# Routed-expert stage: gate/up tail padded to full 128-wide chunks, last expert's down projection re-split, gpsimd drains added

A Trainium2 kernel in raw Bass, reviewed for correctness before it was run.

## The reference

~~~python
import numpy as np
import jax
import jax.numpy as jnp
def _softmax(x, axis=-1):
    return jax.nn.softmax(x, axis=axis)
def _gelu(x):
    return jax.nn.gelu(x, approximate=True)
def _silu(x):
    return jax.nn.silu(x)
def _sigmoid(x):
    return jax.nn.sigmoid(x)
def _layernorm(x, axis=-1, eps=1e-05):
    m = jnp.mean(x, axis=axis, keepdims=True)
    v = jnp.var(x, axis=axis, keepdims=True)
    return (x - m) / jnp.sqrt(v + eps)
def _scatter_add(tgt, idx, src, axis=0):
    return tgt.at[idx].add(src)
def _segment_sum(src, seg, n):
    return jax.ops.segment_sum(src, seg, n)
kernel_name = 'mk_flamingo_gated_d1_seqx_r4_724227'
def setup_inputs(seed: int=0):
    np.random.seed(seed)
    _w = jnp.asarray
    def _rec_inputs():
        import jax
        import jax.numpy as jnp
        _rk = jax.random.key(seed)
        x = -0.000125 + 0.9999 * jax.random.normal(jax.random.fold_in(_rk, 1), (4, 512, 512), jnp.float32)
        _lenS = 512 - jax.random.randint(jax.random.fold_in(_rk, 7), (4,), 0, max(1, 512 // 4) + 1, jnp.int32)
        _lenS2 = 512 - jax.random.randint(jax.random.fold_in(_rk, 8), (4,), 0, max(1, 512 // 4) + 1, jnp.int32)
        itok_BxS_13_99985 = jax.random.randint(jax.random.fold_in(_rk, 11), (4, 512), 13, 99986, jnp.int32)
        _ctx_2048P = jax.random.normal(jax.random.fold_in(_rk, 12), (4, 16, 512), jnp.float32)
        _ctx_2048c = jax.random.dirichlet(jax.random.fold_in(_rk, 512), 0.3 * jnp.ones((16,), jnp.float32), (4, 512))
        _ctx_2048t = jnp.einsum('bsk,bkd->bsd', _ctx_2048c, _ctx_2048P)
        _ctx_2048t = _ctx_2048t * jax.lax.rsqrt(jnp.mean(jnp.square(_ctx_2048t)) + 1e-12) * 0.953939
        ctx_2048 = 6.82029e-06 + 0.0200006 * (_ctx_2048t + 0.3 * jax.random.normal(jax.random.fold_in(_rk, 612), (4, 512, 512), jnp.float32))
        _g = jax.random.normal(jax.random.fold_in(_rk, 9001), (2, 1), jnp.float32)
        _g = jnp.sign(_g) * jnp.maximum(jnp.abs(_g), 1.0) + (_g == 0) * 1.0
        g_xattn = _g[0]
        g_ffn = _g[1]
        return (x, itok_BxS_13_99985, ctx_2048, g_xattn, g_ffn)
    x, itok_BxS_13_99985, ctx_2048, g_xattn, g_ffn = _rec_inputs()
    def _L0_xattn_setup():
        import jax, jax.numpy as jnp
        import numpy as np
        B, S, D = (4, 1024, 512)
        E = 4
        F = 2048 // E
        VOCAB = 25000
        key = jax.random.key(seed)
        k1, k2, k3, k4, k5 = jax.random.split(key, 5)
        hidden_states = jax.random.normal(k1, (B, S, D), dtype=jnp.float32)
        token_ids = jax.random.randint(k2, (B, S), 0, VOCAB, dtype=jnp.int64)
        Wg = jax.random.normal(k3, (E, F, D), dtype=jnp.float32) * 0.02
        Wu = jax.random.normal(k4, (E, F, D), dtype=jnp.float32) * 0.02
        Wd = jax.random.normal(k5, (E, D, F), dtype=jnp.float32) * 0.02
        return {'hidden_states': hidden_states, 'token_ids': token_ids, 'Wg': Wg, 'Wu': Wu, 'Wd': Wd}
    _L0_xattn_all = _L0_xattn_setup()
    _L0_xattn_in = {k: v for k, v in _L0_xattn_all.items() if k in ()}
    del _L0_xattn_all
    def _L0_ffn_setup():
        import jax, jax.numpy as jnp
        import numpy as np
        E = 16
        K = 2
        D = 512
        I = 352
        CAP = 256
        VOCAB = 32320
        key = jax.random.key(seed)
        ks = jax.random.split(key, 11)
        B, S = (4, 256)
        sd = 1.0 / np.sqrt(D)
        si = 1.0 / np.sqrt(I)
        return {'x': jax.random.normal(ks[0], (B, S, D), jnp.float32), 'input_ids': jax.random.randint(ks[1], (B, S), 0, VOCAB, dtype=jnp.int64), 'gate_w': jax.random.normal(ks[2], (E, D), jnp.float32) * sd, 'gate_b': jax.random.normal(ks[3], (E,), jnp.float32) * 0.01, 'W1': jax.random.normal(ks[4], (E, I, D), jnp.float32) * sd, 'W3': jax.random.normal(ks[5], (E, I, D), jnp.float32) * sd, 'W2': jax.random.normal(ks[6], (E, D, I), jnp.float32) * si, 'Ws1': jax.random.normal(ks[7], (I, D), jnp.float32) * sd, 'Ws3': jax.random.normal(ks[8], (I, D), jnp.float32) * sd, 'Ws2': jax.random.normal(ks[9], (D, I), jnp.float32) * si}
    _L0_ffn_all = _L0_ffn_setup()
    _L0_ffn_in = {k: v for k, v in _L0_ffn_all.items() if k in ('input_ids', 'gate_w', 'gate_b', 'W1', 'W3', 'W2', 'Ws1', 'Ws3', 'Ws2')}
    del _L0_ffn_all
    return {'x': x, 'itok_BxS_13_99985': itok_BxS_13_99985, 'ctx_2048': ctx_2048, 'g_xattn': g_xattn, 'g_ffn': g_ffn, 'L0_ffn_input_ids': _L0_ffn_in['input_ids'], 'L0_ffn_gate_w': _L0_ffn_in['gate_w'], 'L0_ffn_gate_b': _L0_ffn_in['gate_b'], 'L0_ffn_W1': _L0_ffn_in['W1'], 'L0_ffn_W3': _L0_ffn_in['W3'], 'L0_ffn_W2': _L0_ffn_in['W2'], 'L0_ffn_Ws1': _L0_ffn_in['Ws1'], 'L0_ffn_Ws3': _L0_ffn_in['Ws3'], 'L0_ffn_Ws2': _L0_ffn_in['Ws2']}
def reference(x, itok_BxS_13_99985, ctx_2048, g_xattn, g_ffn, L0_ffn_input_ids, L0_ffn_gate_w, L0_ffn_gate_b, L0_ffn_W1, L0_ffn_W3, L0_ffn_W2, L0_ffn_Ws1, L0_ffn_Ws3, L0_ffn_Ws2):
    import jax
    import jax.numpy as jnp
    def _L0_xattn_ref(hidden_states, token_ids, Wg, Wu, Wd):
        import jax, jax.numpy as jnp
        import numpy as np
        B, S, D = (4, 1024, 512)
        E = 4
        F = 2048 // E
        VOCAB = 25000
        tokens_per_expert = VOCAB // E
        tid = jnp.clip(token_ids, 0, VOCAB - 1)
        expert_ids = jnp.minimum(tid // tokens_per_expert, E - 1)
        out = jnp.zeros_like(hidden_states)
        for e in range(E):
            g = jax.nn.silu(jnp.einsum('bsd,fd->bsf', hidden_states, Wg[e]))
            u = jnp.einsum('bsd,fd->bsf', hidden_states, Wu[e])
            y = jnp.einsum('bsf,df->bsd', g * u, Wd[e])
            out = jnp.where((expert_ids == e)[..., None], y, out)
        return out
    def _L0_ffn_ref(x, input_ids, gate_w, gate_b, W1, W3, W2, Ws1, Ws3, Ws2):
        import jax, jax.numpy as jnp
        import numpy as np
        E = 16
        K = 2
        D = 512
        I = 352
        CAP = 256
        VOCAB = 32320
        shape = x.shape
        xt = x.reshape(-1, D)
        T = xt.shape[0]
        logits = xt.astype(jnp.float32) @ gate_w.astype(jnp.float32).T
        scores = jnp.sqrt(jax.nn.softplus(logits))
        _, idx = jax.lax.top_k(scores + gate_b, K)
        w = jnp.take_along_axis(scores, idx, axis=1)
        w = w / jnp.sum(w, axis=1, keepdims=True)
        e = idx.reshape(-1)
        onehot = jax.nn.one_hot(e, E, dtype=jnp.int32)
        pos = jnp.sum(onehot * (jnp.cumsum(onehot, axis=0) - 1), axis=1)
        valid = pos < CAP
        posc = jnp.where(valid, pos, 0)
        x_pairs = jnp.repeat(xt, K, axis=0)
        x_pairs = jnp.where(valid[:, None], x_pairs, 0.0)
        buf = jnp.zeros((E, CAP, D), xt.dtype).at[e, posc].add(x_pairs)
        g = jnp.einsum('ecd,eid->eci', buf, W1).astype(jnp.float32)
        u = jnp.einsum('ecd,eid->eci', buf, W3).astype(jnp.float32)
        h = (jax.nn.silu(g) * u).astype(xt.dtype)
        out = jnp.einsum('eci,edi->ecd', h, W2)
        y_pairs = out[e, posc] * (w.reshape(-1) * valid)[:, None]
        y = y_pairs.reshape(T, K, D).sum(axis=1)
        gs = jax.nn.silu((xt @ Ws1.T).astype(jnp.float32))
        us = (xt @ Ws3.T).astype(jnp.float32)
        shared = (gs * us).astype(xt.dtype) @ Ws2.T
        return (y + shared).astype(x.dtype).reshape(shape)
    x = x + jnp.tanh(g_xattn[0]) * _L0_xattn_ref(_layernorm(x, axis=-1), itok_BxS_13_99985, ctx_2048, ctx_2048, ctx_2048)
    x = x + jnp.tanh(g_ffn[0]) * _L0_ffn_ref(_layernorm(x, axis=-1), L0_ffn_input_ids, L0_ffn_gate_w, L0_ffn_gate_b, L0_ffn_W1, L0_ffn_W3, L0_ffn_W2, L0_ffn_Ws1, L0_ffn_Ws3, L0_ffn_Ws2)
    return x
_drawn_inputs = setup_inputs
def setup_inputs(seed=0):
    import zlib
    import numpy as np
    out = dict(_drawn_inputs(seed))
    spreads = {}
    factors = {}
    for name, (base, spread) in spreads.items():
        noise = np.random.default_rng([zlib.crc32(name.encode()), seed]).standard_normal(out[name].shape)
        drawn = base * np.exp(spread * noise) if base else spread * noise
        out[name] = jnp.asarray(drawn.astype(out[name].dtype))
    for name, factor in factors.items():
        out[name] = (out[name] * factor).astype(out[name].dtype)
    return out
~~~

## The kernel before

This version passed the check below.

Parts that the change does not touch are left out, as marked.

~~~python
import math
import numpy as np
import concourse.bass as bass
from concourse import mybir
from contextlib import ExitStack
F32 = mybir.dt.float32
F32R = mybir.dt.float32r
BF16 = mybir.dt.bfloat16
I32 = mybir.dt.int32
ALU = mybir.AluOpType
ACT = mybir.ActivationFunctionType
AX = mybir.AxisListType
P = 128
TOK, D = 2048, 512
KD = D // P
NJ = TOK // P
E1, VOCAB1 = 4, 25000
NT = NJ + E1 - 1
E2, CAP = 16, 256
I_MLP = 352
NI = 3
IP = NI * P
LOG0 = I_MLP - 2 * P
TB = 4
NB = NJ // TB
BT = TB * P
NA = CAP // P
NQ = E2 * NA
EPS = 1e-5
PAD = TOK
C_TRI, C_LOW, C_ONE, C_IOTA = 0, P, 2 * P, 3 * P
C_TOKP, C_TOKJ = 4 * P, 4 * P + NJ
C_ID = C_TOKJ + NJ
C_KEEP = C_ID + P
C_EM = C_KEEP + E2 * NJ
C_SPARE = C_EM + E2
C_RANK = C_SPARE + NQ
C_END = C_RANK + NJ
# ... lines 39 to 52 left out
def gated_layer(nc, x, ids, ctx_t, gates, w13, w2, gate_b, const, out):
    stack = ExitStack()
    with stack:
        def sb(name, shape, dt=F32):
            return stack.enter_context(nc.sbuf_tensor(name, shape, dt))
        def sem(name):
            return stack.enter_context(nc.semaphore(name))
        halves_of_out = out.rearrange("t (h d) -> (t h) d", h=2)
        padded = nc.dram_tensor("padded", (NT * P, D), F32).ap()
        logit_rows = nc.dram_tensor("logit_rows", (TOK, E2), F32).ap()
        PC = KD * IP
        assert PC == NI * D
        SW = 3 * PC
        CX = E1 * KD * D
        slot0 = sb("slot0", [P, 2 * SW], F32R)
        arena = sb("arena", [P, 2 * CX + 4 * KD * P], F32R)
        SLOT = [(slot0[:, 0:SW], slot0[:, SW:2 * SW]),
                (arena[:, 0:SW], arena[:, SW:2 * SW])]
        ctx_hi, ctx_lo = arena[:, 0:CX], arena[:, CX:2 * CX]
        hT = [arena[:, 2 * CX + n * KD * P:2 * CX + (n + 1) * KD * P] for n in range(2)]
        gT = [arena[:, 2 * CX + (2 + n) * KD * P:2 * CX + (3 + n) * KD * P] for n in range(2)]
        bl0 = sb("bl0", [P, 2 * KD * BT], F32R)
        BLK = 2 * KD * BT
        A_H2 = (NB - 1) * BLK
        A_H01 = A_H2 + NB * 2 * BT
        assert A_H2 >= 2 * SW and A_H01 + 4 * BT <= arena.shape[1]
        def halves(ap, n):
            v = ap.rearrange("p (h k n) -> p h k n", h=2, k=KD)
            return v[:, 0], v[:, 1]
        bl = [halves(bl0[:, :], BT)] + [halves(arena[:, b * BLK:(b + 1) * BLK], BT) for b in range(NB - 1)]
        hid2 = arena[:, A_H2:A_H01].rearrange("p (b m n) -> p b m n", b=NB, m=2)
        hid01 = [ap.rearrange("p (m n) -> p m n", m=2)
                 for ap in (arena[:, A_H01:A_H01 + 4 * BT], bl0[:, BLK // 2:BLK])]
        def hidden_of(b, c, m):
            return hid2[:, b, m, :] if c == 2 else hid01[b % 2][:, m, c * BT:(c + 1) * BT]
        REST = I_MLP - P
        WIDTH = [P, REST - P]
        H0 = CAP
        gl = halves(bl0[:, 0:BLK // 2], CAP)
        hid = arena[:, A_H2:A_H2 + 4 * NI * CAP].rearrange("p (r m n) -> p r m n", r=2, m=2)
        raw = sb("raw", [P, 3, PC])
        raw_flat = raw[:, :, :].rearrange("p a b -> p (a b)")
        cst = sb("cst", [P, C_END])
        ident, tri, ones = cst[:, C_ID:C_ID + P], cst[:, C_TRI:C_TRI + P], cst[:, C_ONE:C_ONE + P]
        low_tri = cst[:, C_LOW:C_LOW + P]
        iota = cst[:, C_IOTA:C_IOTA + P]
        tok_part = [cst[:, c:c + NJ] for c in (C_TOKP, C_TOKJ)]
        gate_in = sb("gate_in", [P, 2])
        tg = sb("tg", [P, 2])
        tok_i = sb("tok_i", [P, NJ], I32)
        bias_b = sb("bias_b", [P, E2])
        small = sb("small", [P, 32 * NJ])
        big_all = sb("big", [P, 7 * NJ * E2])
        big = [big_all[:, n * NJ * E2:(n + 1) * NJ * E2].rearrange("p (j e) -> p j e", j=NJ) for n in range(7)]
        qhot = sb("qhot", [P, 2 * NJ * 4 * NQ], BF16)
        small_i = sb("small_i", [P, 6 * NJ], I32)
        digits = sb("digits", [P, P], BF16)
        minus = sb("minus", [P, P], F32R)
# ... lines 111 to 119 left out
        xb = sb("xb", [P, 2, D])
        s_sb = sb("s_sb", [P, NI * CAP])
        gu = sb("gu", [P, NI * CAP])
        xh_sb = sb("xh_sb", [P, 2, 2 * D])
        stats = sb("stats", [P, 2, 6])
# ... lines 125 to 141 left out
        def bank(name):
            return stack.enter_context(nc.psum_tensor(name, [P, 512], F32))
        psT = [bank(f"psT{n}") for n in range(2)]
        psG = [bank(f"psG{n}") for n in range(4)]
        psY = [bank(f"psY{n}") for n in range(2)]
        def row_bank(j):
            return (psG[1], psG[2], psG[3], psY[1])[j][:, :] if j < TB else psT[j % 2][:, :]
        def row_tile(j):
            return ht[:, j % 4, :] if j // TB != 2 else (ys, xa)[j % TB // 2][:, j % 2, :]
        def chunk_cols(ap, first):
            v = ap.rearrange("p (k i) -> p k i", k=KD)
            return v[:, :, 2 * P:IP] if first else v[:, :, 0:2 * P]
        def chunk_bank(n, m):
            return psG[2 * ((n + 1) % 2) + m][:, :]
        in_const, in_rest, in_ids, in_gates, in_bias = (
            sem(n) for n in ("in_const", "in_rest", "in_ids", "in_gates", "in_bias"))
# ... lines 158 to 185 left out
        bT_ps, bT_hi, bT_lo = sem("bT_ps"), sem("bT_hi"), sem("bT_lo")
        gate_ps, up_ps, silu_ready, hid_ready, hid_hi, hid_lo = (
            sem(n) for n in ("gate_ps", "up_ps", "silu_ready", "hid_ready", "hid_hi", "hid_lo"))
        log_copied, log_ps, log_ready = sem("log_copied"), sem("log_ps"), sem("log_ready")
        y2_ps, y2_copied = sem("y2_ps"), sem("y2_copied")
# ... lines 191 to 193 left out
        g_ps, g_hi, g_lo = sem("g_ps"), sem("g_hi"), sem("g_lo")
        up3_ps, silu3, hid3, hid3_hi, hid3_lo = (sem(n) for n in ("up3_ps", "silu3", "hid3", "hid3_hi", "hid3_lo"))
        rest_gT = sem("rest_gT")
        y3_ps, y3_ready = sem("y3_ps"), sem("y3_ready")
        added = [sem(f"added{n}") for n in range(2)]
        block = stack.enter_context(nc.Block())
        def as_f32(ap):
            return ap.bitcast(F32)
        def landed(q, par):
            return 8 * q + 8 * (2 - par)
        def chunks(ap):
            return ap.rearrange("p (k t) -> p k t", k=KD)
        FIRST, LAST = -2, NT + 2
        SPLIT, ROWS0, SPLIT2 = 8, 12, 17
# ... lines 208 to 220 left out
        def have(known, k):
            return known is None or 0 <= known + k < NT
        def had(known, k):
            return known is None or (known > FIRST and 0 <= known - 1 + k < NT)
        def stage3(eng, step):
            for e in range(3):
                step(e, e % 2, e)
            with eng.Fori(0, E2 // 2 - 3) as i:
                step(eng.snap(i * 2 + 3), 1, None)
                step(eng.snap(i * 2 + 4), 0, None)
            for e in range(E2 - 3, E2):
                step(e, e % 2, e)
        def ctx_raw(e):
            if e < 2:
                return raw_flat[:, e * KD * D:(e + 1) * KD * D]
            return (ht if e == 2 else xh_sb)[:, :, :].rearrange("p a d -> p (a d)")
        def piece(ap, c):
            return ap[:, c * PC:(c + 1) * PC]
        def rest_cols(ap, k):
            return ap[:, 0:2 * PC].rearrange("p (c k i) -> p c k i", c=2, k=KD)[:, :, k, P:I_MLP]
        def rest_of(ap, a):
            return ap[:, H0 + a * REST:H0 + (a + 1) * REST]
        def first_at(known):
            return 2 if known == E2 - 1 else 0
        def rest_at(known, a):
            return a if known == E2 - 1 else a + 1
        @block.sync
        def _(sp):
            def load(s, c, known=True):
                if not (known and isinstance(s, int) and s == 0):
                    sp.wait_ge(w_lo[c], s)
                src = (w13[bass.ds(s, 1), :, c, :] if c < 2 else w2[bass.ds(s, 1), :, :])
                sp.dma_start(raw[:, c, :], src.rearrange("a p n -> (a p) n")).then_inc(raw_here[c], 16)
            sp.dma_start(cst[:, 0:C_ID], const[:, 0:C_ID]).then_inc(in_const, 16)
            sp.dma_start(cst[:, C_ID:C_END], const[:, C_ID:C_END]).then_inc(in_rest, 16)
            for e in range(E1):
                sp.dma_start(ctx_raw(e), ctx_t[e, :, :]).then_inc(ctx_here[e], 16)
            sp.dma_start(bias_b[:, :], gate_b).then_inc(in_bias, 16)
            sp.wait_ge(zeroed, 1)
            for a, b in ((a, b) for a in range(NA) for b in range(2)):
                sp.dma_start(out[TOK + a * P:TOK + (a + 1) * P, b * D:(b + 1) * D], zeros[:, :]).then_inc(spare_sent, 16)
            sp.wait_ge(ctx_lo_done, E1)
            for c in range(3):
# ... lines 264 to 286 left out
        def _(pool):
            pool.memset(zeros[:, :], 0.0).then_inc(zeroed, 1)
            def index(n, table, q, col, done, count):
                pool.tensor_copy(cur[:, n:n + 1], table[:, bass.ds(q, 1), col]).then_inc(done, 1)
                pool.wait_ge(done, count)
                pool.nop(nofuse=True)
                return bass.IndirectOffsetOnAxis(ap=cur[:, n:n + 1], axis=0)
            def rows_of(t, col):
                return bass.IndirectOffsetOnAxis(ap=idx1[:, t, col:col + 1], axis=0)
            def gather_xa(t):
                if 4 <= t < 6:
# ... lines 298 to 310 left out
            def ranked(col, j):
                return bass.IndirectOffsetOnAxis(ap=idxc[:, col, j:j + 1], axis=0)
            def rank_gather(j):
                if j == 0:
# ... lines 315 to 353 left out
                pool.wait_ge(y2_copied, j + 1)
                pool.indirect_dma_start(halves_of_out, ranked(1, j), y2[j % 4], None,
                                        compute_op=ALU.add).then_inc(y2_sent[j % 4], 16)
            for j in range(2 * TB):
                send_y2(j)
            def slots(q, col):
                return bass.IndirectOffsetOnAxis(ap=idx2[:, q, col:col + 1], axis=0)
            def gather(e):
                for a in range(NA):
                    n = 2 * (e % 2) + a
                    if e >= 2:
                        pool.wait_ge(g_ps, (e - 2) * NA + a + 1)
                    pool.indirect_dma_start(ht[:, n, :], None, halves_of_out, slots(e * NA + a, 0)).then_inc(g_here[n], 16)
            def add(e):
                for a in range(NA):
                    pool.wait_ge(y3_ready, e * NA + a + 1)
                    if e and a == 0:
                        for b in range(NA):
                            pool.wait_ge(added[b], e * 16)
                    pool.indirect_dma_start(halves_of_out, slots(e * NA + a, 1), y3[e % 2][:, a, :], None,
                                            compute_op=ALU.add).then_inc(added[a], 16)
            pool.wait_ge(r2_idx, 1)
            gather(0)
            gather(1)
            for j in range(2 * TB, NJ - 2):
                send_y2(j)
            gather(2)
            send_y2(NJ - 2)
            gather(3)
            send_y2(NJ - 1)
            gather(4)
            pool.wait_ge(spare_sent, 32 * NA)
            for n in range(4):
                pool.wait_ge(y2_sent[n], 16 * NJ // 4)
            for e in range(E2):
                add(e)
                if e + 5 < E2:
                    gather(e + 5)
        @block.scalar
        def _(act):
            act.dma_start(tok_i[:, :], ids).then_inc(in_ids, 16)
            act.dma_start(gate_in[:, :], gates).then_inc(in_gates, 16)
            act.wait_ge(in_gates, 16)
            act.activation(tg[:, :], gate_in[:, :], ACT.Tanh).then_inc(tg_ready, 1)
            act.wait_ge(in_const, 16)
            act.activation(digits[:, :], iota, ACT.Copy).then_inc(digits_ready, 1)
            act.activation(s_sb[:, D:D + 2], gate_in[:, :], ACT.Silu)
            act.wait_ge(in_rest, 16)
            act.activation(minus[:, :], ident, ACT.Copy, scale=-1.0).then_inc(minus_ready, 1)
            def high_ctx(e):
                act.wait_ge(ctx_here[e], 16)
                act.activation(ctx_hi[:, e * KD * D:(e + 1) * KD * D], ctx_raw(e), ACT.Copy).then_inc(ctx_hi_done, 1)
            def take_rest(e, i):
                act.wait_ge(rest_ps, e * KD + i + 1)
                o = (e * KD + i) * D
                act.activation(ctx_lo[:, o:o + D], psG[i][:, :],
                               ACT.Copy).then_inc(rest_taken if i < KD - 1 else ctx_lo_done, 1)
            high_ctx(0)
            high_ctx(1)
            high_ctx(2)
# ... lines 414 to 422 left out
            def step(t, par, known):
# ... lines 424 to 434 left out
                if have(known, 0):
                    act.wait_ge(p_ps, t + 1)
                    if had(known, 0):
                        act.wait_ge(gu_ready, t)
                    act.activation(s_sb[:, 0:D], psG[0][:, :], ACT.Silu).then_inc(s_ready, 1)
                if have(known, 1):
                    act.wait_ge(hT_ps, t + 2)
# ... lines 442 to 457 left out
            def split_chunks(m, first):
                act.wait_ge(raw_here[m], 16)
                act.activation(chunk_cols(piece(SLOT[0][0], m), first), chunk_cols(raw[:, m, :], first),
                               ACT.Copy).then_inc(third_hi if first else w_hi[m], 1)
            def split(s, c, r):
                act.wait_ge(raw_here[c], 16 * s + 16)
                act.activation(piece(SLOT[r][0], c), raw[:, c, :], ACT.Copy).then_inc(w_hi[c], 1)
            def transposed(j):
                act.wait_ge(bT_ps, j + 1)
                act.activation(bl[j // TB][0][:, :, (j % TB) * P:(j % TB + 1) * P], chunks(row_bank(j)),
                               ACT.Copy).then_inc(bT_hi, 1)
            def silu(n):
                b, c = SEQ[n]
                act.wait_ge(gate_ps, n + 1)
                if n:
# ... lines 473 to 483 left out
            def high(n):
# ... lines 485 to 488 left out
                if c < 2 and b >= 2:
                    act.wait_ge(y2_ps, TB * (b - 1))
                act.activation(hidden_of(b, c, 0), gu[:, 0:BT], ACT.Copy).then_inc(hid_hi, 1)
            def hidden(n):
                silu(n)
# ... lines 494 to 557 left out
            def step(e, r, known):
# ... lines 559 to 561 left out
                def silu(c, dst, src):
                    act.wait_ge(up3_ps, e * NI + c + 1)
                    if known != 0 and c == 0:
                        act.wait_ge(hid3, e * NI)
                    act.activation(dst, src, ACT.Silu).then_inc(silu3, 1)
                def high_first():
                    act.wait_ge(hid3, e * NI + first + 1)
                    act.activation(hid[:, r, 0, 0:CAP], gu[:, 0:CAP], ACT.Copy).then_inc(hid3_hi, 1)
                def high_rest():
                    act.wait_ge(rest_gT, e + 1)
                    act.activation(hid[:, r, 0, CAP:NI * CAP], psG[3][:, :], ACT.Copy).then_inc(hid3_hi, 1)
                if more:
                    split(e + 2, 1, r)
# ... lines 575 to 604 left out
        def _(dve):
            links = [0]
            def link(ins):
                links[0] += 1
                ins.then_inc(chain, 1)
                dve.wait_ge(chain, links[0])
            def S(n, w=1):
                return small[:, n * NJ:(n + w) * NJ]
            def SI(n, w=1):
                return small_i[:, n * NJ:(n + w) * NJ]
            def over(ap, n):
                return ap.unsqueeze(2).to_broadcast([P, ap.shape[1], n])
            def along(ap, n):
                return ap.unsqueeze(1).to_broadcast([P, n, ap.shape[1]])
            def low_ctx(e, part, parts):
# ... lines 620 to 672 left out
            NEWTON = 9
            RS_C = float(np.float32((3 / 256) ** (1 / 7)))
            RS_W = ((3 / 8) ** 2 * RS_C) ** 0.2
            RS_MAGIC = 0x5f3759df - (1 << 22) + int(0.5 * math.log2(2 * RS_C) * (1 << 23))
            def step(t, par, known):
# ... lines 678 to 693 left out
                def gate1():
                    dve.wait_ge(s_ready, t + 1)
                    if had(known, 0):
                        dve.wait_ge(gT_ps, t)
                    dve.tensor_tensor(gu[:, 0:D], s_sb[:, 0:D], psG[0][:, :], ALU.mult).then_inc(gu_ready, 1)
                if known == 0:
                    gate1()
# ... lines 701 to 720 left out
                if one or two:
# ... lines 722 to 730 left out
                    n = [0]
                    def nw(ins):
                        n[0] += 1
                        ins.then_inc(newton, 1)
                        dve.wait_ge(newton, base + n[0])
                    V, Y, T, R, B = (nwt[:, m, cs] for m in range(5))
# ... lines 737 to 819 left out
            def gate(n):
# ... lines 821 to 824 left out
                if n:
                    dve.wait_ge(hid_hi, n)
                    dve.wait_ge(hid_lo, n)
                dve.tensor_tensor(gu[:, 0:BT], s_sb[:, 0:BT], chunk_bank(n, 1), ALU.mult).then_inc(hid_ready, 1)
            def low(n):
                b, c = SEQ[n]
                dve.wait_ge(hid_hi, n + 1)
                dve.tensor_tensor(hidden_of(b, c, 1), gu[:, 0:BT], as_f32(hidden_of(b, c, 0)),
                                  ALU.subtract).then_inc(hid_lo, 1)
            def hidden(n):
                gate(n)
# ... lines 836 to 861 left out
            B = [x_[:, :, :] for x_ in big]
            L = logits[:, :, :]
# ... lines 864 to 903 left out
            for k in range(2):
                link(dve.tensor_tensor(B[6], pick[k], pos, ALU.mult))
                link(dve.tensor_reduce(S(8 + k), B[6], AX.X, ALU.add))
            link(dve.scalar_tensor_tensor(S(10, 2), S(2, 2), float(CAP), S(8, 2), ALU.mult, ALU.add))
            link(dve.tensor_scalar(SI(0, 2), S(10, 2), float(E2 * CAP - 1), None, ALU.add))
            link(dve.tensor_scalar(SI(2, 2), SI(0, 2), P - 1, None, ALU.bitwise_and))
            link(dve.tensor_scalar(SI(4, 2), SI(0, 2), 7, None, ALU.arith_shift_right))
            link(dve.tensor_copy(S(12, 4), SI(2, 4)))
            link(dve.tensor_scalar(S(16, 2), S(8, 2), float(CAP), 1024.0, ALU.is_gt, ALU.mult))
            link(dve.tensor_tensor(S(14, 2), S(14, 2), S(16, 2), ALU.add))
            qn = [along(iota[:, 0:NQ], NJ), [over(S(14 + k), NQ) for k in range(2)]]
            for k in range(2):
                dve.tensor_tensor(onehot[k], along(iota, NJ), over(S(12 + k), P), ALU.is_equal)
                q, tile = q_tok[k], q_w[k][:, :, 0:NQ]
                link(dve.tensor_tensor(tile, qn[0], qn[1][k], ALU.is_equal))
                for m in range(2):
                    i = dve.tensor_tensor(q[:, :, m * NQ:(m + 1) * NQ], tile, over(tok_part[m], NQ), ALU.mult)
                i.then_inc(r2_hot, 1)
                hidden(8 + k)
            dve.wait_ge(r2_src, 1)
            U = [S(n, 2) for n in (16, 18, 20, 22)]
            link(dve.tensor_copy(U[3], psT[1][:, 0:NQ]))
            link(dve.tensor_tensor(U[3], psT[1][:, NQ:2 * NQ], U[3], ALU.add))
            link(dve.tensor_scalar(U[0], U[3], 0.0, None, ALU.is_equal))
            link(dve.tensor_scalar(U[1], U[3], 2.0, 2.0 * PAD + 1, ALU.mult, ALU.add))
            link(dve.scalar_tensor_tensor(idx2[:, :, 0], U[0], -2.0 * PAD, U[1], ALU.mult, ALU.add))
            link(dve.tensor_tensor(U[2], U[0], cst[:, C_SPARE:C_SPARE + NQ], ALU.mult))
            dve.scalar_tensor_tensor(idx2[:, :, 1], U[1], -1.0, U[2], ALU.add, ALU.add).then_inc(r2_idx, 1)
            hidden(10)
            for c in range(2):
                split(1, c, 1)
            hidden(11)
            gathered(0)
            for k in range(2):
                link(dve.tensor_tensor(B[6], pick[k], B[5], ALU.mult))
                link(dve.tensor_reduce(S(5 + k), B[6], AX.X, ALU.add))
            link(dve.tensor_tensor(S(7), S(5), S(6), ALU.add))
            link(dve.reciprocal(S(7), S(7)))
            for k in range(2):
                link(dve.scalar_tensor_tensor(S(5 + k), S(5 + k), tg[:, 1:2], S(7), ALU.mult, ALU.mult))
            dve.wait_ge(r2_idx, 1)
            short = S(22, 2)[:, 0:NJ].bitcast(BF16)
            rest = S(5, 2)
            for m in range(3):
                link(dve.tensor_copy(short, rest))
                link(dve.tensor_copy(S(24 + 2 * m, 2), short))
                if m < 2:
                    link(dve.tensor_tensor(S(30, 2), rest, S(24 + 2 * m, 2), ALU.subtract))
                    rest = S(30, 2)
            def weigh(k):
                for m in (2, 1, 0):
                    w = over(S(24 + 2 * m, 2)[:, k * NJ:(k + 1) * NJ], NQ)
                    i = dve.tensor_tensor(q_w[k][:, :, m * NQ:(m + 1) * NQ], q_w[k][:, :, 0:NQ], w, ALU.mult)
                i.then_inc(r2_whot, 1)
            def step(e, r, known):
                more = known is None or known + 1 < E2
                first, rest = first_at(known), [rest_at(known, a) for a in range(NA)]
                def gate_first():
                    dve.wait_ge(silu3, e * NI + first + 1)
                    if known != 0:
                        dve.wait_ge(hid3_lo, e * 2 - 1)
                    dve.tensor_tensor(gu[:, 0:CAP], s_sb[:, 0:CAP], psG[0][:, CAP:2 * CAP], ALU.mult).then_inc(hid3, 1)
                def gate_rest(a):
                    dve.wait_ge(silu3, e * NI + rest[a] + 1)
                    if known != 0 and a == 0:
                        dve.wait_ge(rest_gT, e)
                    dve.tensor_tensor(rest_of(gu, a), rest_of(s_sb, a), psG[1 + a][:, REST:2 * REST],
                                      ALU.mult).then_inc(hid3, 1)
                def low_first():
                    dve.wait_ge(hid3_hi, e * 2 + 1 + (not more))
                    dve.tensor_tensor(hid[:, r, 1, 0:CAP], gu[:, 0:CAP], as_f32(hid[:, r, 0, 0:CAP]),
                                      ALU.subtract).then_inc(hid3_lo, 1)
                def low_rest():
                    dve.wait_ge(hid3_hi, e * 2 + 1 + more)
                    dve.tensor_tensor(hid[:, r, 1, CAP:NI * CAP], psG[3][:, :], as_f32(hid[:, r, 0, CAP:NI * CAP]),
                                      ALU.subtract).then_inc(hid3_lo, 1)
                if more:
                    split(e + 2, 1, r)
# ... lines 982 to 1007 left out
        def _(pe):
            def product(ps, left, right, n, total):
                for m, (a, b) in enumerate(((0, 0), (0, 1), (1, 0))):
                    ins = pe.matmul(ps, left[a], right[b], start=n == 0 and m == 0, stop=n == total - 1 and m == 2)
                return ins
            def transpose4(ps, src):
                for k in range(KD):
                    ins = pe.transpose(ps[:, k * P:(k + 1) * P], src[:, k * P:(k + 1) * P], ident)
                return ins
            pe.wait_ge(in_const, 16)
            pe.wait_ge(r1_tot, 1)
# ... lines 1019 to 1022 left out
            for j in range(NJ):
                ins = pe.matmul(psY[1][:, 0:2 * NT], onehot1[:, j, :], q_tok[0][:, j, 0:2 * NT], start=j == 0, stop=j == NJ - 1)
            ins.then_inc(r1_src, 1)
            pe.wait_ge(in_rest, 16)
            pe.wait_ge(minus_ready, 1)
# ... lines 1028 to 1053 left out
            def step(t, par, known):
# ... lines 1055 to 1057 left out
                if have(known, -1):
                    pe.wait_ge(gu_ready, t)
                    transpose4(psT[1], gu[:, 0:D]).then_inc(gT_ps, 1)
                if known == NT:
                    half_up(0, 1)
                if have(known, 0):
                    pe.wait_ge(hT_lo, t + 1)
                    for k in range(KD):
                        s = slice(k * P, (k + 1) * P)
                        ins = product(psG[0][:, :], [hT[0][:, s], hT[1][:, s]], ctx(w, k), k, KD)
                    ins.then_inc(p_ps, 1)
                if have(known, 1):
                    pe.wait_ge(h_ready, t + 2)
# ... lines 1071 to 1077 left out
                if have(known, -1):
# ... lines 1079 to 1082 left out
                    for k in range(KD):
                        s = slice(k * P, (k + 1) * P)
                        ins = product(psY[0][:, :], [gT[0][:, s], gT[1][:, s]], ctx(v, k), k, KD)
                    ins.then_inc(y_ps, 1)
                if known == 6:
                    pe.wait_ge(rank_hot, 1)
                    for j in range(NJ):
                        ins = pe.matmul(psY[1][:, 4 * NJ:6 * NJ], onehot1[:, j, :], q_rank[:, j, 0:2 * NJ],
                                        start=j == 0, stop=j == NJ - 1)
                    ins.then_inc(rank_src, 1)
            def half_up(n, m):
                b, c = SEQ[n]
                if m == 0:
                    pe.wait_ge(bT_lo, TB * (b + 1))
                    if n >= 2:
                        pe.wait_ge(hid_ready, n - 1)
                        if SEQ[n - 2][1] == 2:
                            pe.wait_ge(log_copied, SEQ[n - 2][0] + 1)
                    elif n == 1:
                        pe.wait_ge(gu_ready, NT)
                pe.wait_ge(*((third_lo, m + 1) if n == 0 else (w_lo[m], 1)))
                for k in range(KD):
                    o = k * IP + c * P
                    left = [piece(s, m)[:, o:o + P] for s in SLOT[0]]
                    ins = product(chunk_bank(n, m), left, [part[:, k, :] for part in bl[b]], k, KD)
                ins.then_inc((gate_ps, up_ps)[m], 1)
            def up(n):
                half_up(n, 0)
                half_up(n, 1)
            def logits_of(b):
# ... lines 1113 to 1115 left out
                for j in range(TB):
                    s = slice(j * P, (j + 1) * P)
                    t = pe.transpose(psY[1][:, s], log_sb[:, s], ident)
                t.then_inc(log_ps, 1)
            def down(j):
# ... lines 1121 to 1123 left out
                if j % TB == 0:
                    pe.wait_ge(hid_lo, N_OF[b, 1] + 1)
                    pe.wait_ge(w_lo[2], 1)
                if j == 1:
                    pe.wait_ge(log_ready, NB)
                if j >= 2:
                    pe.wait_ge(y2_copied, j - 1)
                for c in range(NI):
                    s = slice((j % TB) * P, (j % TB + 1) * P)
                    left = [hidden_of(b, c, m)[:, s] for m in range(2)]
                    right = [piece(s, 2)[:, c * D:(c + 1) * D] for s in SLOT[0]]
                    ins = product(psY[j % 2][:, :], left, right, c, NI)
                ins.then_inc(y2_ps, 1)
            def to_slots(k, ps, q, ready, n):
                pe.wait_ge(ready, k + 1)
                for j in range(NJ):
                    ins = pe.matmul(ps[:, 0:n], onehot[k][:, j, :], q[k][:, j, :],
                                    start=k == 0 and j == 0, stop=k == 1 and j == NJ - 1)
                return ins
            stage1(pe, step)
            for n in range(1, NB):
                transposed(n * TB)
                transposed(n * TB + 1)
                half_up(n, 0)
                if SEQ[n - 1][1] == 2:
                    logits_of(SEQ[n - 1][0])
                transposed(n * TB + 2)
                transposed(n * TB + 3)
# ... lines 1152 to 1167 left out
            up(9)
            to_slots(0, psT[1], q_tok, r2_hot, 2 * NQ)
            up(10)
            to_slots(1, psT[1], q_tok, r2_hot, 2 * NQ).then_inc(r2_src, 1)
            for j in range(2 * TB, 3 * TB - 1):
                down(j)
            up(11)
            def gathered(e, r, first):
                for a in range(NA):
                    n = 2 * r + a
                    pe.wait_ge(g_here[n], landed(e, r))
                    if not first:
                        pe.wait_ge(g_lo, (e - 1) * NA + a + 1)
                    transpose4(psT[a], ht[:, n, :]).then_inc(g_ps, 1)
            def out3(e, r, a, parts, known):
                if known is None or known >= 1:
                    pe.wait_ge(y3_ready, (e - 1) * NA + a + 1)
                elif a == 0:
                    pe.wait_ge(r2_w, 1)
                for n in parts:
                    c = ORDER3[n]
                    o, w = c * CAP + a * P, P if c < 2 else WIDTH[1]
                    left = [hid[0:w, 1 - r, m, o:o + P] for m in range(2)]
                    right = [piece(s, 2)[0:w, c * D:(c + 1) * D] for s in SLOT[r]]
                    ins = product(psY[a][:, :], left, right, n, NI)
                if parts[-1] == NI - 1:
                    ins.then_inc(y3_ps, 1)
            ORDER3 = (1, 2, 0)
            def down3(e, r, a, known):
                pe.wait_ge(hid3_lo, (e + 1) * 2)
                pe.wait_ge(w_lo[2], e + 2)
                out3(e, r, a, range(NI), known)
            def first_up(e, r, known):
                if known != 0:
                    pe.wait_ge(hid3, (e - 1) * NI + 1)
                for m in range(2):
                    for k in range(KD):
                        left = [piece(s, m)[:, k * IP:k * IP + P] for s in SLOT[1 - r]]
                        ins = product(psG[0][:, m * CAP:(m + 1) * CAP], left, [part[:, k, :] for part in gl], k, KD)
                ins.then_inc(up3_ps, 1)
            def rest_up(e, r, a, known):
                if known != 0:
                    pe.wait_ge(hid3, (e - 1) * NI + a + 2)
                ps = psG[1 + a][:, 0:2 * REST].rearrange("p (c i) -> p c i", c=2)
                for k in range(KD):
                    left = [part[:, k, a * P:(a + 1) * P] for part in gl]
                    ins = product(ps, left, [rest_cols(s, k) for s in SLOT[1 - r]], k, KD)
                ins.then_inc(up3_ps, 1)
            def rest_transposed(e, known):
                pe.wait_ge(hid3, e * NI + rest_at(known, 1) + 1)
                if known != 0:
                    pe.wait_ge(hid3_lo, e * 2)
                for a in range(NA):
                    for c in range(2):
                        o = c * CAP + a * P
                        ins = pe.transpose(psG[3][0:WIDTH[c], o:o + P],
                                           rest_of(gu, a)[:, c * P:c * P + WIDTH[c]], ident)
                ins.then_inc(rest_gT, 1)
            def step(e, r, known):
                pe.wait_ge(g_lo, (e + 1) * NA)
                for m in range(2):
                    pe.wait_ge(w_lo[m], e + 2)
                if known != E2 - 1:
                    first_up(e, r, known)
                rest_up(e, r, 0, known)
                rest_up(e, r, 1, known)
                if known != E2 - 1:
                    gathered(e + 1, 1 - r, False)
                last = None if known is None else known - 1
                if known == 0:
                    pe.wait_ge(y2_copied, NJ - 1)
                    to_slots(0, psY[0], q_w, r2_whot, 3 * NQ)
                    to_slots(1, psY[0], q_w, r2_whot, 3 * NQ).then_inc(r2_wsrc, 1)
                    down(NJ - 1)
                else:
                    down3(e - 1, r, 0, last)
                rest_transposed(e, known)
                if known != 0:
                    down3(e - 1, r, 1, last)
                if known == E2 - 1:
                    first_up(e, r, known)
                    pe.wait_ge(w_lo[2], e + 2)
                    for n in (range(NI - 1), range(NI - 1, NI)):
                        pe.wait_ge(hid3_lo, e * 2 + 1 + (n[-1] == NI - 1))
                        for a in range(NA):
                            out3(e, 1 - r, a, n, known)
            gathered(0, 0, True)
            for j in range(TB * (NB - 1) - 1, NJ - 1):
                down(j)
            stage3(pe, step)
SEQ = [(0, 2), (0, 0), (1, 2), (2, 2), (3, 2), (0, 1)] + [(b, c) for b in range(1, NB) for c in range(2)]
N_OF = {bc: n for n, bc in enumerate(SEQ)}
def S12(small):
    return small[:, 12 * NJ:13 * NJ]
def kernel(**inputs):
    import concourse.bacc as bacc
    from concourse.bass_utils import run_bass_kernel_spmd
    f = {k: np.asarray(v) for k, v in inputs.items()}
    def side(w):
        e = w.shape[0]
        t = np.zeros((e, P, KD, IP), w.dtype)
        t[:, :, :, :I_MLP] = w.reshape(e, I_MLP, KD, P).transpose(0, 3, 2, 1)
        return t
    def down(w):
        e = w.shape[0]
        t = np.zeros((e, IP, D), w.dtype)
        t[:, :I_MLP, :] = w.transpose(0, 2, 1)
        return t.reshape(e, NI, P, D).transpose(0, 2, 1, 3).reshape(e, P, NI * D)
    w1 = side(np.concatenate([f["L0_ffn_Ws1"][None], f["L0_ffn_W1"]]))
    w3 = side(np.concatenate([f["L0_ffn_Ws3"][None], f["L0_ffn_W3"]]))
# ... lines 1278 to 1290 left out
    args = [nc.dram_tensor(k, v.shape, mybir.dt.from_np(v.dtype), kind="ExternalInput").ap() for k, v in arrays.items()]
    args.append(nc.dram_tensor("out", (TOK + CAP, 2 * D), F32, kind="ExternalOutput").ap())
# ... lines 1293 to 1296 left out
~~~

## The change

The 352-wide expert hidden dimension is 128 + 224, and its last chunk used 96-row transposes and 96-row contractions. The change spaces the two 224-wide tails of `gu` and `s_sb` at 256 columns and zeroes the 32 pad columns of `gu` once. Every transpose and down matmul can then run at a full 128. It also moves one piece of the last expert's second down product behind the wait for the final hidden chunk, and drains the gpsimd engine after experts 4 and 12.

~~~diff
--- before.py
+++ after.py
@@ -85,9 +85,8 @@
                  for ap in (arena[:, A_H01:A_H01 + 4 * BT], bl0[:, BLK // 2:BLK])]
         def hidden_of(b, c, m):
             return hid2[:, b, m, :] if c == 2 else hid01[b % 2][:, m, c * BT:(c + 1) * BT]
         REST = I_MLP - P
-        WIDTH = [P, REST - P]
         H0 = CAP
         gl = halves(bl0[:, 0:BLK // 2], CAP)
         hid = arena[:, A_H2:A_H2 + 4 * NI * CAP].rearrange("p (r m n) -> p r m n", r=2, m=2)
         raw = sb("raw", [P, 3, PC])
@@ -238,9 +237,9 @@
             return ap[:, c * PC:(c + 1) * PC]
         def rest_cols(ap, k):
             return ap[:, 0:2 * PC].rearrange("p (c k i) -> p c k i", c=2, k=KD)[:, :, k, P:I_MLP]
         def rest_of(ap, a):
-            return ap[:, H0 + a * REST:H0 + (a + 1) * REST]
+            return ap[:, H0 + a * CAP:H0 + a * CAP + REST]
         def first_at(known):
             return 2 if known == E2 - 1 else 0
         def rest_at(known, a):
             return a if known == E2 - 1 else a + 1
@@ -371,8 +370,9 @@
                         for b in range(NA):
                             pool.wait_ge(added[b], e * 16)
                     pool.indirect_dma_start(halves_of_out, slots(e * NA + a, 1), y3[e % 2][:, a, :], None,
                                             compute_op=ALU.add).then_inc(added[a], 16)
+            DRAINED = (4, 12)
             pool.wait_ge(r2_idx, 1)
             gather(0)
             gather(1)
             for j in range(2 * TB, NJ - 2):
@@ -388,8 +388,10 @@
             for e in range(E2):
                 add(e)
                 if e + 5 < E2:
                     gather(e + 5)
+                if e in DRAINED:
+                    pool.drain()
         @block.scalar
         def _(act):
             act.dma_start(tok_i[:, :], ids).then_inc(in_ids, 16)
             act.dma_start(gate_in[:, :], gates).then_inc(in_gates, 16)
@@ -932,8 +934,10 @@
             hidden(10)
             for c in range(2):
                 split(1, c, 1)
             hidden(11)
+            dve.wait_ge(hid_lo, len(SEQ))
+            dve.memset(gu[:, H0:H0 + NA * CAP].rearrange("p (a n) -> p a n", a=NA)[:, :, REST:CAP], 0.0)
             gathered(0)
             for k in range(2):
                 link(dve.tensor_tensor(B[6], pick[k], B[5], ALU.mult))
                 link(dve.tensor_reduce(S(5 + k), B[6], AX.X, ALU.add))
@@ -1185,11 +1189,11 @@
                 elif a == 0:
                     pe.wait_ge(r2_w, 1)
                 for n in parts:
                     c = ORDER3[n]
-                    o, w = c * CAP + a * P, P if c < 2 else WIDTH[1]
-                    left = [hid[0:w, 1 - r, m, o:o + P] for m in range(2)]
-                    right = [piece(s, 2)[0:w, c * D:(c + 1) * D] for s in SLOT[r]]
+                    o = c * CAP + a * P
+                    left = [hid[:, 1 - r, m, o:o + P] for m in range(2)]
+                    right = [piece(s, 2)[:, c * D:(c + 1) * D] for s in SLOT[r]]
                     ins = product(psY[a][:, :], left, right, n, NI)
                 if parts[-1] == NI - 1:
                     ins.then_inc(y3_ps, 1)
             ORDER3 = (1, 2, 0)
@@ -1219,10 +1223,10 @@
                     pe.wait_ge(hid3_lo, e * 2)
                 for a in range(NA):
                     for c in range(2):
                         o = c * CAP + a * P
-                        ins = pe.transpose(psG[3][0:WIDTH[c], o:o + P],
-                                           rest_of(gu, a)[:, c * P:c * P + WIDTH[c]], ident)
+                        s = H0 + a * CAP + c * P
+                        ins = pe.transpose(psG[3][:, o:o + P], gu[:, s:s + P], ident)
                 ins.then_inc(rest_gT, 1)
             def step(e, r, known):
                 pe.wait_ge(g_lo, (e + 1) * NA)
                 for m in range(2):
@@ -1246,12 +1250,14 @@
                     down3(e - 1, r, 1, last)
                 if known == E2 - 1:
                     first_up(e, r, known)
                     pe.wait_ge(w_lo[2], e + 2)
-                    for n in (range(NI - 1), range(NI - 1, NI)):
-                        pe.wait_ge(hid3_lo, e * 2 + 1 + (n[-1] == NI - 1))
-                        for a in range(NA):
-                            out3(e, 1 - r, a, n, known)
+                    pe.wait_ge(hid3_lo, e * 2 + 1)
+                    out3(e, 1 - r, 0, range(NI - 1), known)
+                    out3(e, 1 - r, 1, range(1), known)
+                    pe.wait_ge(hid3_lo, e * 2 + 2)
+                    out3(e, 1 - r, 0, range(NI - 1, NI), known)
+                    out3(e, 1 - r, 1, range(1, NI), known)
             gathered(0, 0, True)
             for j in range(TB * (NB - 1) - 1, NJ - 1):
                 down(j)
             stage3(pe, step)
~~~

## The check

The check is the build for the chip, then a run in the instruction-level simulator with its race detector on. The run must end, and the outputs must be finite and agree with the reference within bounds. The ways it can end:

A. it passes
B. a data race: two accesses to the same memory (SBUF, PSUM or DRAM) that nothing orders, a PSUM bank conflict among them
C. a semaphore race: a wait that different increments can meet, or an increment or clear that is not ordered with a wait and can change what the wait sees
D. deadlock or hang: instructions wait on each other for ever, whether the build finds the cycle, the simulator stops, or the run times out
E. NaN or inf turns up in an output or on the way
F. wrong values: finite, but they differ from the reference by more than the check allows
G. a read of memory that was never written or still holds another tile's data, or an access out of bounds
H. the build refuses the kernel: no space, an operand or instruction that the hardware rules do not allow, or a check of the builder such as low-precision accumulation
I. the chip stops the program with an error

## The review, before the run

**Pad columns of `gu` (least trusted place).** With `H0 = 256`, `REST = 224` and `CAP = 256`, the tails lie at 256..480 and 512..736. The pads are 480..512 and 736..768, and `gu` is 768 wide, so everything is in bounds. The memset view `[:, :, REST:CAP]` names exactly those two 32-column strips.

Stage 2 writes `gu[:, 0:BT]`, which is 0..512, so the first pad would be dirty if the memset came early. It follows `hidden(11)` and `dve.wait_ge(hid_lo, len(SEQ))`.
- `SEQ` has 6 + 6 = 12 entries, and `low(n)` increments `hid_lo` once per entry. `down` for the last block already waits for `N_OF[3,1] + 1 = 12`, so the count is reached.
- `low(11)` waits for `hid_hi` 12, so ScalarE's last read of `gu` has ended. The new wait covers the DVE's own read.
- In stage 3, the visible writers touch only 0..256 (`gate_first`) and the two 224-wide tails, so the zeros persist through the loop.

**Memset to TensorE.** The memset carries no increment. TensorE waits on `hid3`, raised by later DVE instructions on the same in-order queue. The passing version relies on the same form: the `onehot[k]` write has no increment, and a later instruction raises `r2_hot`. No later DVE instruction reads the pads. The `link` chain also separates the memset from the first `gate_rest`.

**Transposes.** `s = H0 + a*CAP + c*P` gives 256, 384, 512 and 640. For c = 1 the block is 96 data columns plus 32 zeros. Outputs at 0, 128, 256 and 384 now cover all of `psG[3]`, so the full-bank reads in `high_rest` and `low_rest` see current data in partitions 96..127. Bank ordering is unchanged: `hid3_lo >= e*2` before the write, `rest_gT` before ScalarE, `hid3_hi` before the DVE.

**Down matmul at 128 rows.** Rows 96..127 of `hid` chunk 2 are zero in the high half, and 0 − 0 in the low half. `high_rest` and `low_rest` already wrote all 128 partitions. The matching `w2` rows are zero from the host `down()`, and the load and the ScalarE split cover full rows. The DVE split is not shown, but stage 2 reads full rows of the pieces in slot 0. The extra terms are 0·0, so neither NaN nor a changed value arises. `w_lo[2] >= e+2` orders the weights.

**`s_sb`.** `rest_of` moves `gu` and `s_sb` together, and tail 1 ends at 736. The early dummy Silu at columns 512..513 is on ScalarE, the engine that later rewrites them.

**Last expert, e = 15.** `rest` is [0, 1] and `first` is 2, so `low_rest` makes `hid3_lo` 31 and `low_first` makes it 32. `ORDER3 = (1, 2, 0)`.
- After 31: bank `psY[0]` takes chunks 1 and 2, and `psY[1]` takes chunk 1.
- After 32: `psY[0]` takes chunk 0, and `psY[1]` takes chunks 2 and 0.

Each bank gets parts 0, 1, 2 once, with one start and one stop. `y3_ps` still rises for a = 0, then a = 1. The `y3_ready` waits of 29 and 30 come in the old order and before the same `hid3_lo` wait, so no cycle is added.

**`hid` reuse.** It spans 3072 columns and so overlaps stage-2 blocks 0..2 only. `down(NJ - 1)` in step 0 reads block 3 and stays clear.

**Pool drains.** After e = 4, `add(4)` and `gather(9)` have been issued. After e = 12 there is no further gather. Issued DMAs do not wait on semaphores, so a drain cannot wait on later work. The ordering in this loop still rests on `added[b]`, `g_ps` and `y3_ready`.

**Build.** Both visible uses of `WIDTH` are gone. A use in an unshown line would be a name error, which is unlikely. The memset is an ordinary strided fp32 operand, and SBUF size is unchanged.

Chances: A 91%, B 3%, C 1%, D 1%, E 0.5%, F 1%, G 1%, H 1%, I 0.5%.
Forecast: A.

## The result

The version passed the check.

## An earlier try

An earlier version of this change failed with a data race:

~~~text
RaceCondition: Single-core race (core 0)
WRITE(gu) without proper synchronization with prior op READ(gu) which is DVE instruction #524, but this WRITE is only synchronized with DVE instructions through #523.
Prior Instruction I-2827 : DVE TensorTensor wait:S[hid_hi]>=12 out=[dt.float32r@bl0_set+3584:[[4096, 128], [1, 512]]] in=[dt.float32@gu_set:[[768, 128], [1, 512]], dt.float32@bl0_set+2560:[[4096, 128], [1, 512]]] op=AluOpType.subtract  update:S[hid_lo]++1
Current Instruction I-2828 : DVE Memset out=[dt.float32@gu_set+480:[[768, 128], [256, 2], [1, 32]]] mode=Const constant=0 
~~~

From that version to this one:

~~~diff
--- before.py
+++ after.py
@@ -929,18 +929,19 @@
             link(dve.tensor_scalar(U[0], U[3], 0.0, None, ALU.is_equal))
             link(dve.tensor_scalar(U[1], U[3], 2.0, 2.0 * PAD + 1, ALU.mult, ALU.add))
             link(dve.scalar_tensor_tensor(idx2[:, :, 0], U[0], -2.0 * PAD, U[1], ALU.mult, ALU.add))
             link(dve.tensor_tensor(U[2], U[0], cst[:, C_SPARE:C_SPARE + NQ], ALU.mult))
             dve.scalar_tensor_tensor(idx2[:, :, 1], U[1], -1.0, U[2], ALU.add, ALU.add).then_inc(r2_idx, 1)
             hidden(10)
             for c in range(2):
                 split(1, c, 1)
             hidden(11)
+            dve.wait_ge(hid_lo, len(SEQ))
             dve.memset(gu[:, H0:H0 + NA * CAP].rearrange("p (a n) -> p a n", a=NA)[:, :, REST:CAP], 0.0)
             gathered(0)
             for k in range(2):
                 link(dve.tensor_tensor(B[6], pick[k], B[5], ALU.mult))
                 link(dve.tensor_reduce(S(5 + k), B[6], AX.X, ALU.add))
             link(dve.tensor_tensor(S(7), S(5), S(6), ALU.add))
             link(dve.reciprocal(S(7), S(7)))
             for k in range(2):
                 link(dve.scalar_tensor_tensor(S(5 + k), S(5 + k), tg[:, 1:2], S(7), ALU.mult, ALU.mult))
~~~

## Which parts matter

Each of these was run through the same check:

- the change without its part at lines 375 to 392 (from `pool.wait_ge(r2_idx, 1)`) of the kernel before: passed the check
- the change without its part at lines 936 to 936 (from `gathered(0)`) of the kernel before: produced NaN or inf ("NonfiniteError: psG3 has 4096 nan elements, 6.25%")

## Why

**The wait before the memset.** The earlier try lacked only `dve.wait_ge(hid_lo, len(SEQ))`, and it failed.
- The memset writes `gu` columns 480..512 and 736..768.
- The prior instruction is the subtract in `low(11)`, which reads `gu[:, 0:BT]`, columns 0..512. The two overlap in 480..512.
- Both run on the same engine, in program order, and the race detector still refused them: "this WRITE is only synchronized with DVE instructions through #523", while the read is #524.

The new wait closes this. `SEQ` has 1 + 1 + 3 + 1 + 6 = 12 entries, and `low(n)` raises `hid_lo` once for each. The value 12 therefore means that `low(11)` has completed.

A wait of 11 would not cover that subtract. The ScalarE readers are covered as well, because the subtract itself waits for `hid_hi` 12.

**The memset itself.** With the part at `gathered(0)` left out, `psG3` has 4096 NaN elements.
- Stage 2 fills `gu` columns 0..512, so the first pad holds finite leftovers.
- No printed line other than the memset writes columns 736..768. That strip is 128 × 32 = 4096 elements.
- Transposed from `s = H0 + a * CAP + c * P` with a = 1 and c = 1, it lands in `psG[3]`, partitions 96..127, columns 384..512. That is 32 × 128 = 4096 elements, or 6.25% of the bank.

The tool gives only the count. The choice of strip comes from reading the code.

**The first pad.** Leaving only that strip unzeroed was not run. By reading, its finite leftovers would meet rows of w2 that the host leaves at zero, since `down(w)` fills only `t[:, :I_MLP, :]`. They would then add nothing to the result.

**From memset to TensorE.** The memset raises no semaphore. Later DVE instructions on the same queue do: the `link` chain waits on some of them, and `gate_rest` raises `hid3`. TensorE waits on `hid3` in `rest_transposed` before it reads the pads. The detector accepts this. Its message also counts one engine's synchronisation as "through" an instruction number.

**Full-height transposes and contractions.** The four outputs start at 0, 128, 256 and 384 and cover all of `psG[3]`. `high_rest` and `low_rest` already read that whole bank. The pad rows become 0 in the high half and 0 − 0 in the low half. The extra 32 rows of each chunk-2 contraction therefore add products of zeros. A nonzero host pad would also meet zeros here. A NaN on either side would not vanish.

**The last expert.** For e = 15, `low_rest` brings `hid3_lo` to 31 and `low_first` brings it to 32.
- `psY[0]` receives parts 0 and 1, then part 2.
- `psY[1]` receives part 0, then parts 1 and 2.

Each bank sees `start` once, at part 0, and `stop` once, at part 2. `y3_ps` rises once per bank, a = 0 first. Had the second range been left at `range(NI - 1, NI)`, chunk 2 would be missing from `psY[1]` and the values would be wrong. That was not run.

**The drains.** The version without the part at lines 375 to 392 also passed. The drains are therefore not needed for this check. The runs do not show what else they change.

**Not settled.** The re-split of the last expert and the full-height matmuls were not run apart from the rest. Several lines that touch the slots and `hid` are left out above.

## On a chip

The simulator's pass says nothing of speed, and nothing shown tells whether the two `pool.drain()` calls matter on a chip. The Trainium skill's "Debugging Trainium Hangs" lists too many descriptors on the Pool queue as a cause of hangs.

## The review in hindsight

The forecast was right, and the deciding step was the count on `hid_lo`. The review saw that stage 2 writes `gu` columns 0..512, so the first pad lies inside the range that `low(11)` reads. It then counted twelve increments and closed the matter with "The new wait covers the DVE's own read". The earlier try failed at exactly that pair of instructions.

Its check of `psG[3]` coverage, its part-by-part count for the last expert and its view that the drains cannot block also agree with the runs.

One thing was left unsaid. The review treats the two pads alike and speaks only of the first as possibly dirty. It does not say that no printed line other than the memset writes columns 736..768, which makes the memset a matter of NaN and not of tidiness. The widths it had already worked out, 0..512 for stage 2 and 512..736 for the second tail, show this.

## What to carry to other kernels

When a partial-width operand is widened to full width, list for each pad strip what wrote it last; here a strip that nothing wrote brought NaN in the simulator, through the transpose into `psG[3]`, and a zero weight on the other side does not remove it. When a one-off clear is added to a scratch buffer, look for each engine's last access to any overlapping column, the same engine's included, and check that a wait orders the clear after its completion. The failed try shows that program order on one engine did not satisfy the detector.
